# A change to a kernel

A Trainium2 kernel in Tile. Each change is traced through the code before it is run; then its result is given, and at the end why.

## The kernel

This version passes the check below.

~~~python
from contextlib import ExitStack
import concourse.bass as bass
import concourse.tile as tile
from concourse import mybir
from concourse.bass import ds, ts
from concourse.masks import make_identity
from concourse._compat import with_exitstack
F32 = mybir.dt.float32
I32 = mybir.dt.int32
ALU = mybir.AluOpType
AX = mybir.AxisListType
COND_SCALING = 2.0
@with_exitstack
def kernel_body(
    ctx: ExitStack,
    tc: tile.TileContext,
    x: bass.AP,
    itok: bass.AP,
    w: bass.AP,
    bias: bass.AP,
    cond_a: bass.AP,
    cond_b: bass.AP,
    proj: bass.AP,
    ffn_b: bass.AP,
    out: bass.AP,
):
    nc = tc.nc
    P = 128
    Q = 32
    NQ = P // Q
    B, T, D = x.shape
    DO = w.shape[0]
    NP = proj.shape[1]
    ER = ffn_b.shape[0]
    E = NP - ER
    R = ER // E
    NJ = D // P
    NO = DO // P
    DQ = D // NQ
    U = 256
    UPB = T // U
    NU = B * UPB
    TPU = U // P
    NG = U // Q
    GJ = 4
    PH = P // 2
    HB = B // 2
    assert B * R == P and ER == P
    const = ctx.enter_context(tc.tile_pool(name="const", bufs=1))
    cpool = ctx.enter_context(tc.tile_pool(name="cpool", bufs=6))
    rpool = ctx.enter_context(tc.tile_pool(name="rpool", bufs=4))
    xpool = ctx.enter_context(tc.tile_pool(name="xpool", bufs=5))
    dpool = ctx.enter_context(tc.tile_pool(name="dpool", bufs=2))
    small = ctx.enter_context(tc.tile_pool(name="small", bufs=2))
    ps_s = ctx.enter_context(tc.tile_pool(name="ps_s", bufs=2, space=bass.MemoryType.PSUM))
    def chunked(copy, dst, src):
        copy(
            dst.rearrange("p j (i a) -> p j i a", a=Q),
            src.rearrange("p (i j a) -> p j i a", i=NQ, a=Q),
        )
    it_i = const.tile([P, B], I32, name="it_i")
    nc.gpsimd.dma_start(out=it_i, in_=itok.to_broadcast([P, B]))
    pj = cpool.tile([P, NO, NP], F32, tag="c", name="pj")
    proj_v = proj.rearrange("(c p) e -> p c e", p=P)
    bias_sb = const.tile([P, NO], F32, name="bias_sb")
    fb = const.tile([P, NJ, P], F32, name="fb")
    w_tiles = []
    def load_w(oc):
        wt = rpool.tile([P, D], F32, tag="r", name=f"w_{oc}")
        nc.sync.dma_start(out=wt, in_=w[ts(oc, P), :])
        w_tiles.append(wt)
    units = [UPB * (b + h * HB) + k for b in range(HB) for h in range(2) for k in range(UPB)]
    x_tiles = {}
    def rows_of(dram, u):
        b, k = divmod(u, UPB)
        return dram[b, ts(k, U), :].rearrange("(g t) (i d) -> i t g d", t=Q, i=NQ)
    def load_x(u):
        xt = xpool.tile([P, NG, DQ], F32, tag="x", name=f"x_{u}")
        src = rows_of(x, u)
        for i, eng in ((0, nc.sync), (2, nc.scalar), (1, nc.sync), (3, nc.scalar)):
            eng.dma_start(out=xt[ts(i, Q)], in_=src[i])
        x_tiles[u] = xt
    nc.scalar.dma_start(out=pj[:, :2], in_=proj_v[:, :2])
    load_w(0)
    nc.scalar.dma_start(out=pj[:, 2:], in_=proj_v[:, 2:])
    nc.scalar.dma_start(out=bias_sb, in_=bias)
    for oc in range(1, 3):
        load_w(oc)
    ident = const.tile([P, P], F32, name="ident")
    make_identity(nc, ident)
    own_i = const.tile([P, B], I32, name="own_i")
    nc.gpsimd.iota(own_i, pattern=[[-R, B]], base=0, channel_multiplier=1)
    own = const.tile([P, B], F32, name="own")
    nc.vector.tensor_copy(own, own_i)
    ge0 = const.tile([P, B], F32, name="ge0")
    nc.vector.tensor_scalar(ge0, own, 0.0, None, ALU.is_ge)
    mask = const.tile([P, B], F32, name="mask")
    nc.vector.tensor_scalar(mask, own, float(R - 1), None, ALU.is_le)
    nc.vector.tensor_tensor(mask, mask, ge0, ALU.mult)
    rank_i = const.tile([P, E], I32, name="rank_i")
    nc.gpsimd.iota(rank_i, pattern=[[-1, E]], base=E, channel_multiplier=0)
    rank = const.tile([P, E], F32, name="rank")
    nc.vector.tensor_copy(rank, rank_i)
    it_f = const.tile([P, B], F32, name="it_f")
    nc.vector.tensor_scalar(it_f, it_i, float(R), None, ALU.mult)
    nc.vector.tensor_tensor(it_f, it_f, own, ALU.add)
    nc.vector.tensor_tensor(it_f, it_f, mask, ALU.mult)
    row_f = const.tile([P, 1], F32, name="row_f")
    nc.vector.tensor_reduce(row_f, it_f, AX.X, ALU.add)
    row_i = const.tile([P, 1], I32, name="row_i")
    nc.vector.tensor_copy(row_i, row_f)
    ad_b = rpool.tile([P, DO], F32, tag="r", name="ad_b")
    nc.gpsimd.indirect_dma_start(
        out=ad_b,
        out_offset=None,
        in_=cond_b,
        in_offset=bass.IndirectOffsetOnAxis(ap=row_i, axis=0),
    )
    ad_ar = rpool.tile([P, D], F32, tag="r", name="ad_ar")
    nc.gpsimd.indirect_dma_start(
        out=ad_ar,
        out_offset=None,
        in_=cond_a,
        in_offset=bass.IndirectOffsetOnAxis(ap=row_i, axis=0),
    )
    ad_a = const.tile([P, NJ, P], F32, name="ad_a")
    chunked(nc.gpsimd.tensor_copy, ad_a, ad_ar)
    c_sb = cpool.tile([P, NJ, NP], F32, tag="c", name="c_sb")
    GRP = 512 // NP
    groups = [(j0, min(GRP, NJ - j0)) for j0 in range(0, NJ, GRP)]
    c0b = const.tile([P, NP], F32, name="c0b")
    gm = const.tile([P, B, NP], F32, name="gm")
    with tc.tile_pool(name="ps_c", bufs=len(groups), space=bass.MemoryType.PSUM) as ps_c:
        pcs = [
            ps_c.tile([P, GRP, NP], F32, tag="pc", name=f"pc_{j0}") for j0, n in groups
        ]
        def fold_w(oc):
            wv = dpool.tile([P, NJ, P], F32, tag="d", name=f"wv_{oc}")
            chunked(nc.scalar.copy, wv, w_tiles[oc])
            for pc, (j0, n) in zip(pcs, groups):
                for k in range(n):
                    nc.tensor.matmul(
                        pc[:, k, :],
                        wv[:, j0 + k, :],
                        pj[:, oc, :],
                        start=(oc == 0 and k == 0),
                        stop=(oc == NO - 1),
                        skip_group_check=True,
                    )
                if oc == NO - 1:
                    nc.scalar.copy(c_sb[:, j0 : j0 + n, :], pc[:, :n, :])
        def adapter():
            pb = ps_s.tile([1, NP], F32, tag="s", name="pb")
            for oc in range(NO):
                nc.tensor.matmul(
                    pb,
                    bias_sb[:, oc : oc + 1],
                    pj[:, oc, :],
                    start=(oc == 0),
                    stop=(oc == NO - 1),
                )
            c0 = const.tile([1, NP], F32, name="c0")
            nc.vector.tensor_copy(c0, pb)
            nc.gpsimd.partition_broadcast(c0b, c0)
            ad_bT = rpool.tile([P, NO, P], F32, tag="r", name="ad_bT")
            for g in range(NO // 4):
                pt = ps_s.tile([P, 4, P], F32, tag="s", name=f"pbT_{g}")
                for k in range(4):
                    nc.tensor.transpose(pt[:, k, :], ad_b[:, ts(4 * g + k, P)], ident)
                nc.scalar.copy(ad_bT[:, 4 * g : 4 * g + 4, :], pt)
            pg = ps_s.tile([P, NP], F32, tag="s", name="pg")
            for oc in range(NO):
                nc.tensor.matmul(
                    pg,
                    ad_bT[:, oc, :],
                    pj[:, oc, :],
                    start=(oc == 0),
                    stop=(oc == NO - 1),
                )
            g_sb = const.tile([P, NP], F32, name="g_sb")
            nc.vector.tensor_copy(g_sb, pg)
            for b in range(B):
                nc.vector.tensor_scalar(
                    gm[:, b, :], g_sb, mask[:, b : b + 1], COND_SCALING, ALU.mult, ALU.mult
                )
        for oc in range(NO):
            fold_w(oc)
            if oc + 3 < NO:
                load_w(oc + 3)
            if oc == 2:
                fbr = rpool.tile([P, D], F32, tag="r", name="fbr")
                nc.scalar.dma_start(out=fbr, in_=ffn_b)
                chunked(nc.gpsimd.tensor_copy, fb, fbr)
            if oc in (3, 6, 9, 12):
                load_x(units[oc // 3 - 1])
            if oc == NO // 2:
                adapter()
    ps_m = ctx.enter_context(tc.tile_pool(name="ps_m", bufs=2, space=bass.MemoryType.PSUM))
    ps_d = ctx.enter_context(tc.tile_pool(name="ps_d", bufs=2, space=bass.MemoryType.PSUM))
    m_tiles = {}
    def fold_adapters(b):
        pair = (b, b + HB)
        for bb in pair:
            m_tiles[bb] = cpool.tile([P, NJ, NP], F32, tag="c", name=f"m_{bb}")
        for j0, n in groups:
            pms = [
                ps_m.tile([P, GRP, NP], F32, tag="m", name=f"pm_{bb}_{j0}") for bb in pair
            ]
            for k in range(n):
                for h, bb in enumerate(pair):
                    nc.tensor.matmul(
                        pms[h][:, k, :],
                        ad_a[ts(h, PH), j0 + k, :],
                        gm[ts(h, PH), bb, :],
                        start=True,
                        stop=True,
                    )
            for h, bb in enumerate(pair):
                nc.vector.tensor_tensor(
                    m_tiles[bb][:, j0 : j0 + n, :],
                    c_sb[:, j0 : j0 + n, :],
                    pms[h][:, :n, :],
                    ALU.add,
                )
    xT_tiles = {}
    wh_tiles = {}
    whT_tiles = {}
    def turn_x(u, t):
        xT = rpool.tile([P, NJ, P], F32, tag="r", name=f"xT_{u}_{t}")
        nc.vector.transpose(
            xT.rearrange("p j (g t) -> p g j t", t=Q),
            x_tiles[u][:, ts(t, NQ), :].rearrange("p g (j a) -> p g j a", a=Q),
        )
        xT_tiles[u, t] = xT
    def heads(u, t):
        xT = xT_tiles.pop((u, t))
        m = m_tiles[u // UPB]
        ph = ps_s.tile([P, NP], F32, tag="s", name=f"ph_{u}_{t}")
        for j in range(NJ):
            nc.tensor.matmul(
                ph, xT[:, j, :], m[:, j, :], start=(j == 0), stop=(j == NJ - 1)
            )
        n = f"{u}_{t}"
        hl = small.tile([P, NP], F32, tag="hl", name=f"hl_{n}")
        nc.vector.tensor_tensor(hl, ph, c0b, ALU.add)
        top = small.tile([P, 1], F32, tag="top", name=f"top_{n}")
        nc.vector.tensor_reduce(top, hl[:, ER:NP], AX.X, ALU.max)
        key = small.tile([P, E], F32, tag="key", name=f"key_{n}")
        nc.vector.tensor_scalar(key, hl[:, ER:NP], top, None, ALU.is_equal)
        nc.vector.tensor_tensor(key, key, rank, ALU.mult)
        win = small.tile([P, 1], F32, tag="win", name=f"win_{n}")
        nc.vector.tensor_reduce(win, key, AX.X, ALU.max)
        rw = small.tile([P, E], F32, tag="rw", name=f"rw_{n}")
        nc.vector.tensor_scalar(rw, rank, win, top, ALU.is_equal, ALU.mult)
        wh = small.tile([P, ER], F32, tag="wh", name=f"wh_{n}")
        nc.vector.tensor_tensor(
            wh.rearrange("p (e r) -> p e r", r=R),
            hl[:, :ER].rearrange("p (e r) -> p e r", r=R),
            rw.unsqueeze(2).to_broadcast([P, E, R]),
            ALU.mult,
        )
        wh_tiles[u, t] = wh
    def turn_heads(u):
        pw = ps_s.tile([P, TPU, P], F32, tag="s", name=f"pw_{u}")
        for t in range(TPU):
            nc.tensor.transpose(pw[:, t, :], wh_tiles.pop((u, t)), ident)
        whT = small.tile([P, U], F32, tag="whT", name=f"whT_{u}")
        nc.scalar.copy(whT.rearrange("p (t q) -> p t q", q=P), pw)
        whT_tiles[u] = whT
    def delta(u, j0):
        pd = ps_d.tile([P, GJ, U], F32, tag="d", name=f"pd_{u}_{j0}")
        for k in range(GJ):
            nc.tensor.matmul(pd[:, k, :], fb[:, j0 + k, :], whT_tiles[u], start=True, stop=True)
        dl = dpool.tile([P, NG, GJ * Q], F32, tag="d", name=f"dl_{u}_{j0}")
        nc.vector.transpose(
            dl.rearrange("p g (k a) -> p k g a", a=Q),
            pd.rearrange("p k (g t) -> p k g t", t=Q),
        )
        xs = x_tiles[u][:, :, ds(j0 * Q, GJ * Q)]
        nc.gpsimd.tensor_tensor(xs, xs, dl, ALU.add)
    def store(u):
        xt = x_tiles.pop(u)
        dst = rows_of(out, u)
        for i, eng in ((0, nc.sync), (2, nc.gpsimd), (1, nc.sync), (3, nc.gpsimd)):
            eng.dma_start(out=dst[i], in_=xt[ts(i, Q)])
    with tc.manual_schedule():
        fold_adapters(0)
        for t in range(TPU):
            turn_x(units[0], t)
        for n in range(NU + 1):
            u = units[n] if n < NU else None
            v = units[n - 1] if n else None
            w_ = units[n + 1] if n + 1 < NU else None
            if u is not None:
                heads(u, 0)
            if v is not None:
                delta(v, 0)
                delta(v, GJ)
            if w_ is not None:
                turn_x(w_, 0)
            if u is not None:
                heads(u, 1)
            if v is not None:
                delta(v, 2 * GJ)
                delta(v, 3 * GJ)
                store(v)
                if n + 3 < NU:
                    load_x(units[n + 3])
            if w_ is not None:
                turn_x(w_, 1)
            if u is not None:
                turn_heads(u)
                if n % (2 * UPB) == 2 * UPB - 2 and n // (2 * UPB) + 1 < HB:
                    fold_adapters(n // (2 * UPB) + 1)
def kernel(
    x,
    itok_B_0_23,
    L0_cond_W,
    L0_cond_b,
    L0_cond_lora_As,
    L0_cond_lora_Bs,
    L0_ffn_route_w,
    L0_ffn_A,
    L0_ffn_Bw,
):
    import numpy as np
    import concourse.bacc as bacc
    from concourse.bass_utils import run_bass_kernel_spmd
    slots, d, r = L0_cond_lora_As.shape
    e, do, _ = L0_ffn_Bw.shape
    laid = {
        "x": np.asarray(x),
        "itok": np.asarray(itok_B_0_23).reshape(1, -1),
        "w": np.asarray(L0_cond_W),
        "bias": np.asarray(L0_cond_b).reshape(-1, 128).T,
        "cond_a": np.asarray(L0_cond_lora_As).transpose(0, 2, 1).reshape(slots * r, d),
        "cond_b": np.asarray(L0_cond_lora_Bs).reshape(slots * r, -1),
        "proj": np.concatenate(
            [np.asarray(L0_ffn_A).reshape(e * r, -1), np.asarray(L0_ffn_route_w)]
        ).T,
        "ffn_b": np.asarray(L0_ffn_Bw).transpose(0, 2, 1).reshape(e * r, do),
    }
    nc = bacc.Bacc("TRN2", target_bir_lowering=False, num_devices=1)
    arrays, args = {}, []
    for name, a in laid.items():
        a = np.ascontiguousarray(a)
        arrays[f"in_{name}_dram"] = a
        args.append(
            nc.dram_tensor(
                f"in_{name}_dram", a.shape, mybir.dt.from_np(a.dtype), kind="ExternalInput"
            ).ap()
        )
    args.append(nc.dram_tensor("out_0_dram", x.shape, F32, kind="ExternalOutput").ap())
    with tile.TileContext(nc) as tc:
        kernel_body(tc, *args)
    res = run_bass_kernel_spmd(nc, [arrays], core_ids=[0])
    return res.results[0]["out_0_dram"]
~~~

## The check

Each version is built for the chip and then run in the instruction-level simulator with its race detector on. The run must end, and the outputs must be finite and agree with the reference within bounds. A version can fail by a data race, a semaphore race, a deadlock, NaN or inf, wrong values, a read of memory that it has not written, or a refusal by the build. The simulator fills memory that was never written with NaN and refuses most reads of bytes that still belong to an earlier tile. Tile gives a tile its slot at its first write; tiles of one tag take their slots in the order in which the code first writes them, while other ready work may be reordered; a deadlock over slots is found when the kernel is built.

## Change 1, to the kernel above

~~~diff
--- before.py
+++ after.py
@@ -58,6 +58,7 @@
             dst.rearrange("p j (i a) -> p j i a", a=Q),
             src.rearrange("p (i j a) -> p j i a", i=NQ, a=Q),
         )
+    ctx.enter_context(tc.manual_schedule())
     it_i = const.tile([P, B], I32, name="it_i")
     nc.gpsimd.dma_start(out=it_i, in_=itok.to_broadcast([P, B]))
     pj = cpool.tile([P, NO, NP], F32, tag="c", name="pj")
@@ -84,7 +85,7 @@
     load_w(0)
     nc.scalar.dma_start(out=pj[:, 2:], in_=proj_v[:, 2:])
     nc.scalar.dma_start(out=bias_sb, in_=bias)
-    for oc in range(1, 3):
+    for oc in range(1, 4):
         load_w(oc)
     ident = const.tile([P, P], F32, name="ident")
     make_identity(nc, ident)
@@ -109,14 +110,15 @@
     nc.vector.tensor_reduce(row_f, it_f, AX.X, ALU.add)
     row_i = const.tile([P, 1], I32, name="row_i")
     nc.vector.tensor_copy(row_i, row_f)
-    ad_b = rpool.tile([P, DO], F32, tag="r", name="ad_b")
+    raw = [xpool.tile([P, 2, D], F32, tag="x", name=f"raw_{k}") for k in range(2)]
+    ad_b = raw[0][:, 0, :]
     nc.gpsimd.indirect_dma_start(
         out=ad_b,
         out_offset=None,
         in_=cond_b,
         in_offset=bass.IndirectOffsetOnAxis(ap=row_i, axis=0),
     )
-    ad_ar = rpool.tile([P, D], F32, tag="r", name="ad_ar")
+    ad_ar = raw[0][:, 1, :]
     nc.gpsimd.indirect_dma_start(
         out=ad_ar,
         out_offset=None,
@@ -149,7 +151,7 @@
                     )
                 if oc == NO - 1:
                     nc.scalar.copy(c_sb[:, j0 : j0 + n, :], pc[:, :n, :])
-        def adapter():
+        def fold_bias():
             pb = ps_s.tile([1, NP], F32, tag="s", name="pb")
             for oc in range(NO):
                 nc.tensor.matmul(
@@ -162,12 +164,13 @@
             c0 = const.tile([1, NP], F32, name="c0")
             nc.vector.tensor_copy(c0, pb)
             nc.gpsimd.partition_broadcast(c0b, c0)
-            ad_bT = rpool.tile([P, NO, P], F32, tag="r", name="ad_bT")
-            for g in range(NO // 4):
-                pt = ps_s.tile([P, 4, P], F32, tag="s", name=f"pbT_{g}")
-                for k in range(4):
-                    nc.tensor.transpose(pt[:, k, :], ad_b[:, ts(4 * g + k, P)], ident)
-                nc.scalar.copy(ad_bT[:, 4 * g : 4 * g + 4, :], pt)
+        ad_bT = raw[1][:, 1, :].rearrange("p (c q) -> p c q", q=P)
+        def turn_adapters(g):
+            pt = ps_s.tile([P, 4, P], F32, tag="s", name=f"pbT_{g}")
+            for k in range(4):
+                nc.tensor.transpose(pt[:, k, :], ad_b[:, ts(4 * g + k, P)], ident)
+            nc.scalar.copy(ad_bT[:, 4 * g : 4 * g + 4, :], pt)
+        def project_adapters():
             pg = ps_s.tile([P, NP], F32, tag="s", name="pg")
             for oc in range(NO):
                 nc.tensor.matmul(
@@ -185,16 +188,21 @@
                 )
         for oc in range(NO):
             fold_w(oc)
-            if oc + 3 < NO:
-                load_w(oc + 3)
+            if oc + 4 < NO:
+                load_w(oc + 4)
             if oc == 2:
-                fbr = rpool.tile([P, D], F32, tag="r", name="fbr")
+                fbr = raw[1][:, 0, :]
                 nc.scalar.dma_start(out=fbr, in_=ffn_b)
                 chunked(nc.gpsimd.tensor_copy, fb, fbr)
-            if oc in (3, 6, 9, 12):
+            if oc in (3, 6, 9):
                 load_x(units[oc // 3 - 1])
-            if oc == NO // 2:
-                adapter()
+            if oc == 7:
+                fold_bias()
+            if oc in (8, 9, 10, 11):
+                turn_adapters(oc - 8)
+            if oc == 12:
+                project_adapters()
+                load_x(units[3])
     ps_m = ctx.enter_context(tc.tile_pool(name="ps_m", bufs=2, space=bass.MemoryType.PSUM))
     ps_d = ctx.enter_context(tc.tile_pool(name="ps_d", bufs=2, space=bass.MemoryType.PSUM))
     m_tiles = {}
@@ -283,35 +291,34 @@
         dst = rows_of(out, u)
         for i, eng in ((0, nc.sync), (2, nc.gpsimd), (1, nc.sync), (3, nc.gpsimd)):
             eng.dma_start(out=dst[i], in_=xt[ts(i, Q)])
-    with tc.manual_schedule():
-        fold_adapters(0)
-        for t in range(TPU):
-            turn_x(units[0], t)
-        for n in range(NU + 1):
-            u = units[n] if n < NU else None
-            v = units[n - 1] if n else None
-            w_ = units[n + 1] if n + 1 < NU else None
-            if u is not None:
-                heads(u, 0)
-            if v is not None:
-                delta(v, 0)
-                delta(v, GJ)
-            if w_ is not None:
-                turn_x(w_, 0)
-            if u is not None:
-                heads(u, 1)
-            if v is not None:
-                delta(v, 2 * GJ)
-                delta(v, 3 * GJ)
-                store(v)
-                if n + 3 < NU:
-                    load_x(units[n + 3])
-            if w_ is not None:
-                turn_x(w_, 1)
-            if u is not None:
-                turn_heads(u)
-                if n % (2 * UPB) == 2 * UPB - 2 and n // (2 * UPB) + 1 < HB:
-                    fold_adapters(n // (2 * UPB) + 1)
+    fold_adapters(0)
+    for t in range(TPU):
+        turn_x(units[0], t)
+    for n in range(NU + 1):
+        u = units[n] if n < NU else None
+        v = units[n - 1] if n else None
+        w_ = units[n + 1] if n + 1 < NU else None
+        if u is not None:
+            heads(u, 0)
+        if v is not None:
+            delta(v, 0)
+            delta(v, GJ)
+        if w_ is not None:
+            turn_x(w_, 0)
+        if u is not None:
+            heads(u, 1)
+        if v is not None:
+            delta(v, 2 * GJ)
+            delta(v, 3 * GJ)
+            store(v)
+            if n + 3 < NU:
+                load_x(units[n + 3])
+        if w_ is not None:
+            turn_x(w_, 1)
+        if u is not None:
+            turn_heads(u)
+            if n % (2 * UPB) == 2 * UPB - 2 and n // (2 * UPB) + 1 < HB:
+                fold_adapters(n // (2 * UPB) + 1)
 def kernel(
     x,
     itok_B_0_23,
~~~

### Trace

1. The diff, hunk by hunk.
- `ctx.enter_context(tc.manual_schedule())` now stands before the first DMA. The inner `with tc.manual_schedule():` is removed and its body dedented.
- `range(1, 4)` preloads w_0..w_3 in rpool, tag "r", 4 slots.
- `raw_0`, `raw_1` are `[P, 2, D]` tiles in xpool, tag "x", 5 slots. `ad_b`, `ad_ar` become halves of raw_0.
- `adapter()` is split into `fold_bias`, `turn_adapters(g)` and `project_adapters`. `ad_bT` is half 1 of raw_1.
- `load_w(oc + 4)` replaces `load_w(oc + 3)`. `fbr` is half 0 of raw_1. The x loads move to 3, 6, 9 and 12, and the adapter steps to oc 7, 8..11 and 12.

2. Sizes. `delta` covers j0 = 0, 4, 8, 12 with GJ = 4, so NJ = 16 and D = 2048, as full column coverage demands. An x tile is `[P, NG, DQ]` = 8 × 512 = 4096 fp32, 16 KiB per partition. A raw tile is 2 × 2048 = 4096 fp32, the same. The tag's maximum does not grow, and no pool's `bufs` changes, so SBUF use stays put.

3. Does `ad_b`, formerly `[P, DO]`, fit `raw[0][:, 0, :]`, which is D wide? That needs DO = D. DO is not printed by the input lines. The loop constants 8..11 for four groups of four chunks match NO = 16, and the old `oc in (3, 6, 9, 12)` needs NO above 12 for units[3] to be loaded. With NO = 16, `NO // 4` is 4, so `oc - 8` gives g = 0..3 and all 16 chunks of `ad_bT` are written before `project_adapters` reads them. The shape of DO is left out; everything printed points at 2048.

4. rpool, tag "r", run by hand. First writes: w_0, w_1, w_2, w_3 fill four slots. At oc = 0 `fold_w(0)` copies w_0 into wv_0, then `load_w(4)` takes w_0's slot. At oc = 7, w_11 takes w_7's slot after `fold_w(7)`. At oc = 11, w_15 takes w_11's. oc = 12 has 16 < 16 false. `w_tiles[oc]` is indexed by append order 0..15, each appended before its fold. Then xT tiles take slots of w_12 onwards, whose readers are all earlier in the code. No occupant's last reader stands after the next occupant's first write.

5. xpool, tag "x". First writes in code order: raw_0 by the indirect DMA, raw_1 by `nc.scalar.dma_start(out=fbr, in_=ffn_b)` at oc = 2, x of units[0], [1], [2] at oc = 3, 6, 9. That is five. The sixth, units[3] at oc = 12, needs raw_0. Its readers are `chunked(nc.gpsimd.tensor_copy, ad_a, ad_ar)`, long before, and the transposes of `turn_adapters(0..3)` at oc = 8..11. All precede oc = 12.

6. The seventh is units[4] at n = 1 (n + 3 = 4). It needs raw_1, whose accessors are the fbr DMA and its copy to `fb`, the `ad_bT` copies, and the matmuls of `project_adapters` at oc = 12. All precede it. At n = 2 units[5] takes the slot of units[0], whose `store(v)` was at n = 1. The last load is at n = NU − 4. Had units[3], still the sixth, been loaded before the ScalarE copy of `fold_w(11)`, a cycle would exist; the placement after `project_adapters()` avoids it.

7. Fixed order now binds each engine in the preamble. Is there a cross-engine cycle?
- GpSimd: itok DMA, identity, two iotas, indirect DMAs waiting on `row_i`, the ad_a copy, the fb copy waiting on the ACT-issued fbr, then `partition_broadcast` waiting on c0.
- VectorE: own, mask, `row_i` need only the iotas and itok, all earlier on GpSimd.
- ScalarE: pj and bias DMAs, wv_0..wv_2 copies, the fbr DMA, wv_3 and so on. wv_2 needs the matmuls on wv_0 (dpool has 2 slots), earlier on PE.
- PE: `fold_w(0)` needs wv_0 and pj; the transposes at oc = 8 need ad_b and ident, which depend on GpSimd and VectorE preamble work only.
- Sync: w_{oc+4} waits for ScalarE's copy of w_oc, already behind it in code order.
Every wait points backwards in the code, so no cycle forms.

8. ScalarE at oc = 12 issues two of the four loads of units[3], waiting on raw_0. That wait needs PE transposes of oc = 11 and the DMA-fed GpSimd copy. PE at oc = 11 needs a ps_s slot: pbT_3 follows pbT_1, whose ScalarE evacuation was issued at oc = 9. Nothing later on ScalarE is required.

9. PSUM. NP = ER + E = 128 + E. With R = 16, for instance, NP is 136, GRP = 3 and six groups, giving 6 + 2 banks as before. The pool widths are unedited. `turn_adapters` now runs between accumulating fold matmuls: could a transpose clear an open group's bits? The Trainium skill's PSUM page confines the clear to the bank and quadrants written. pt is a ps_s tile and the groups are ps_c tiles, in separate banks. `pg` and `pb` each run their whole chain without another writer in their bank.

10. Are the raw_1 halves overlapping? `[:, 0, :]` and `[:, 1, :]` are disjoint; fbr is written by DMA, ad_bT by `nc.scalar.copy`. Half 1 is fully written by four copies of 512 columns before `pg` reads it. No NaN bytes are read. In raw_0 both halves are fully written by the two gathers over 128 rows.

11. Operand legality. The gathers' destinations are slices with 2048 contiguous elements per partition, partition in dim 0, in SBUF. `ad_bT` is a free-dimension split of a contiguous slice. The transposes read `[P, 128]` slices. GpSimd still reads only SBUF.

12. Values. `gm` is written at oc = 12 and `c0b` at oc = 7, before `fold_adapters(0)` and `heads`. `fold_bias` reads bias_sb and the full pj. The arithmetic is untouched.

13. Contexts. On exit the stack closes ps_d and ps_m, then the schedule, then the other pools; ps_c opens and closes inside the schedule. How the builder treats pools opened inside a manual schedule is not printed. The former code already recycled tag slots, including held `m_tiles`, within it. cpool's order pj, c_sb, m pairs is unchanged.

14. Weighing. The riskiest new access is the load of units[3] into raw_0's slot while ad_b might still be transposed. It is closed by `if oc in (8, 9, 10, 11): turn_adapters(oc - 8)` standing before the oc = 12 load, with Tile's release wait on all accessors. The residual doubt is the builder under a whole-kernel manual schedule. The forecast is a pass.

Verdict before the run: it passes the check (chance of passing: 83 in 100).

### Result

The version passed the check. It also gave the right result on a Trainium2 chip.

## Why change 1 passed

A near version deadlocked:

~~~text
DeadlockException: Deadlock detected!
Tile fbr_200 (needed by I-201, InstDMACopy from kernel.py::196) is waiting for a slot of tag 'r' of pool 'rpool' (bufs=4); all of that tag's slots are held by ad_b_118, w_3_158, w_4_178, w_5_198.
If the tiles on a line above must be live at the same time, raise bufs= for their tag or give some of them another tag.
  line 361, in kernel: with tile.TileContext(nc) as tc:
~~~

From that version to this one (the hunks that bear on the fault; 4 others are left out):

~~~diff
--- before.py
+++ after.py
@@ -111,5 +111,6 @@
     row_i = const.tile([P, 1], I32, name="row_i")
     nc.vector.tensor_copy(row_i, row_f)
-    ad_b = rpool.tile([P, DO], F32, tag="r", name="ad_b")
+    raw = [xpool.tile([P, 2, D], F32, tag="x", name=f"raw_{k}") for k in range(2)]
+    ad_b = raw[0][:, 0, :]
     nc.gpsimd.indirect_dma_start(
         out=ad_b,
@@ -190,11 +189,11 @@
         for oc in range(NO):
             fold_w(oc)
-            if oc + 3 < NO:
-                load_w(oc + 3)
+            if oc + 4 < NO:
+                load_w(oc + 4)
             if oc == 2:
-                fbr = rpool.tile([P, D], F32, tag="r", name="fbr")
+                fbr = raw[1][:, 0, :]
                 nc.scalar.dma_start(out=fbr, in_=ffn_b)
                 chunked(nc.gpsimd.tensor_copy, fb, fbr)
-            if oc in (3, 6, 9, 12):
+            if oc in (3, 6, 9):
                 load_x(units[oc // 3 - 1])
             if oc == 7:
@@ -204,4 +203,5 @@
             if oc == 12:
                 project_adapters()
+                load_x(units[3])
     ps_m = ctx.enter_context(tc.tile_pool(name="ps_m", bufs=2, space=bass.MemoryType.PSUM))
     ps_d = ctx.enter_context(tc.tile_pool(name="ps_d", bufs=2, space=bass.MemoryType.PSUM))
~~~

The place where the near version broke is `fbr` at `oc == 2`. In the near version `fbr` took tag 'r', four slots. By then `load_w(oc + 3)` had brought in w_5, so `ad_b`, w_3, w_4 and w_5 held them all, as the message lists. `ad_b` is last read by `turn_adapters`, which this version calls at `oc in (8, 9, 10, 11)`. w_3 is freed by `fold_w(3)`, whose `nc.scalar.copy` stands in code after `fbr`'s own `nc.scalar.dma_start`. With the whole preamble under `tc.manual_schedule()`, nothing later can move ahead, so the slot wait closes on itself.

Here `fbr = raw[1][:, 0, :]` lies in an 'x' tile, and `ad_b` is half of raw_0. At `oc == 2` only raw_0 holds one of the five 'x' slots. Tag 'r' then carries weights alone in the preamble; each `load_w(oc + 4)` follows the fold that frees its slot. `load_x(units[3])` reuses raw_0 after its last reader.

The original kernel also put `ad_b` and `fbr` in 'r'. Its preamble stood outside the manual schedule, so `fold_w(3)`'s copy could likely go first. The rule, that a tile waits while all of its tag's slots are held by tiles whose last readers are fixed behind it, comes from the message and the code.

The trace in hindsight. The forecast was right. Steps 4 and 5 decided it: in the preamble 'r' rotates over weights only, and raw_0, raw_1 and three x tiles are the five 'x' occupants before units[3]. Their counts hold on recount. Step 14 named the units[3] load as riskiest, while the near run broke at `fbr`; steps 4 and 5 close that place too. Step 1 is wrong in one detail: the x loads did not move to oc 3, 6, 9 and 12, for the old `if oc in (3, 6, 9, 12)` already had them there, and only the load at 12 now stands behind `project_adapters()`; the verdict did not rest on it. Step 3 (DO = D) and step 13 (builder under a whole-kernel schedule) rested on lines not printed; the pass settles both for this case. Step 6's remark about an earlier units[3] load was not run.

To carry over. When a manual schedule is widened over code that the scheduler could reorder before, list for each first write of a tag which tiles hold its slots and whether each one's last reader stands earlier in the code.
